# A change to a kernel

A Trainium2 kernel in raw Bass. Each change is traced through the code before it is run; then its result is given, and at the end why.

## The inputs

From the reference program:

~~~python
kernel_name = 'mk_perceiver_d1_seqx_r4_c85bb1'
~~~

The reference program's inputs, by name, type and shape:

~~~text
x: float32 [32, 64, 512]
ctx_2048: float32 [32, 256, 512]
mask_BxSx4224_bf0: bool [32, 64, 1056]
L0_xattn_wq: float32 [512, 512]
L0_xattn_wk: float32 [512, 512]
L0_xattn_wv: float32 [512, 512]
L0_xattn_wo: float32 [512, 512]
L0_attn_W_Q: float32 [16, 512, 128]
L0_attn_b_Q: float32 [16, 128]
L0_attn_W_K: float32 [16, 512, 128]
L0_attn_b_K: float32 [16, 128]
L0_attn_W_V: float32 [16, 512, 128]
L0_attn_b_V: float32 [16, 128]
L0_attn_W_O: float32 [16, 128, 512]
L0_attn_b_O: float32 [512]
L0_ffn_gate_up_packed: int32 [2816, 64]
L0_ffn_gate_up_scales: float16 [4, 2816]
L0_ffn_down_packed: int32 [512, 176]
L0_ffn_down_scales: float16 [11, 512]
~~~

## The kernel

This version passes the check below. Parts that the changes do not touch are left out, as marked.

~~~python
from contextlib import ExitStack
import concourse.bass as bass
from concourse import mybir
F32 = mybir.dt.float32
F16 = mybir.dt.float16
I32 = mybir.dt.int32
ALU = mybir.AluOpType
ACT = mybir.ActivationFunctionType
P = 128
B, S, D = 32, 64, 512
KV = 256
TOK = B * S
TILE = 512
NT = TOK // TILE
TT = TILE // P
KD = D // P
HEADS, DH = 16, 128
HALF = DH // 2
PAIRS = HEADS // 2
# ... lines 20 to 27 left out
XATTN_SCALE = float(D) ** -0.5
HEAD_SCALE = float(DH) ** -0.5
# ... lines 30 to 76 left out
    var, half, y, y2 = stat["var"], stat["half"], stat["y"], stat["y2"]
# ... lines 78 to 90 left out
    def done(ins, wait=True):
# ... lines 92 to 111 left out
        to, from_ = dst[:, i, :], src[:, i, :]
# ... lines 113 to 129 left out
NH = TOK // HALF_TILE
def xattn_phase(nc, psum, ident, x_rows, ctx_kv, ctx_t, wq, wk, wv, wo, identity, x1_rows, w_hi, w_lo, w_rows, xn, stat,
                head_weights, hqk_hi, hqk_lo):
    with ExitStack() as ctx:
        def sb(name, shape, dt):
            return ctx.enter_context(nc.sbuf_tensor("xa_" + name, shape, dt))
        def sem(name):
            return ctx.enter_context(nc.semaphore("xa_" + name))
        xt_hi, xt_lo = sb("xt_hi", [P, 2, KD, HALF_TILE], F16), sb("xt_lo", [P, 2, KD, HALF_TILE], F16)
        q_t, k_t = sb("q_t", [P, 2, KD, HALF_TILE], F32), sb("k_t", [P, 2, KD, HALF_TILE], F32)
        v_new = sb("v_new", [P, 2, D], F32)
        kv = sb("kv", [P, 2, 4, D], F32)
# ... lines 142 to 146 left out
        att = sb("att", [P, 2, D], F32)
        att_hi, att_lo = sb("att_hi", [P, 2, KD, P], F16), sb("att_lo", [P, 2, KD, P], F16)
        x1 = sb("x1", [P, 2, 2, D], F32)
        rows_loaded = [sem("rows0_loaded"), sem("rows1_loaded")]
        x_loaded, res_loaded = [sem("x0_loaded"), sem("x1_loaded")], [sem("res0_loaded"), sem("res1_loaded")]
        first_x1_loaded = sem("first_x1_loaded")
        kv_loaded, kv_t_loaded = [sem(f"kv{p}_loaded") for p in range(2)], [sem(f"kv_t{p}_loaded") for p in range(2)]
        w_hi_done, w_lo_done = sem("w_hi_done"), sem("w_lo_done")
        head_hi_done, head_lo_done = sem("head_hi_done"), sem("head_lo_done")
        ln_step, xn_ready, xt_hi_done = sem("ln_step"), sem("xn_ready"), sem("xt_hi_done")
        x1_ln_step, x1_ready = sem("x1_ln_step"), sem("x1_ready")
        top_found, low_top_ready = sem("top_found"), sem("low_top_ready")
        inv_ready, att_hi_done = sem("inv_ready"), sem("att_hi_done")
        identity_loaded, zeros_set = sem("identity_loaded"), sem("zeros_set")
        x1_stored = [sem("even_x1_stored"), sem("odd_x1_stored")]
        turn_x = [(("x", i), 6 + i) for i in range(2)]
        before = turn_x + [(("q", i), 2 + i) for i in range(2)] + [(("k", i), 6 + i) for i in range(2)] + \
# ... lines 164 to 178 left out
        def rows_of(tensor, first, n):
            return tensor[first:first + n, :].rearrange("(b p) d -> p b d", p=P)
# ... lines 181 to 184 left out
        def _(sp):
            def load_x(j):
                sp.dma_start(xn[:, 2 * (j % 2):2 * (j % 2) + 2, :], rows_of(x_rows, j * HALF_TILE, HALF_TILE)).then_inc(x_loaded[j % 2], 16)
            def load_weight(i, w):
                sp.dma_start(w_rows[:, i % 2, :].rearrange("p (b d) -> p b d", d=D), rows_of(w, 0, D)).then_inc(rows_loaded[i % 2], 16)
# ... lines 190 to 193 left out
            def load_residual(j):
                sp.dma_start(x1[:, j % 2, :, :], rows_of(x_rows, j * HALF_TILE, HALF_TILE)).then_inc(res_loaded[j % 2], 16)
# ... lines 196 to 215 left out
            for j in range(NH):
# ... lines 217 to 231 left out
                if j == NH - 2:
# ... lines 233 to 236 left out
                    sp.dma_start(xn[:, :, :], rows_of(x1_rows, 0, TILE)).then_inc(first_x1_loaded, 16)
# ... lines 238 to 245 left out
                for p in range(2):
                    banks.wait_moved(sp, j, ("out", p))
                    sp.dma_start(x1_rows[(2 * j + p) * P:(2 * j + p + 1) * P, :], x1[:, j % 2, p, :]).then_inc(x1_stored[j % 2], 16)
# ... lines 249 to 255 left out
        def _(pe):
# ... lines 257 to 281 left out
            def project_v(j, p):
# ... lines 283 to 286 left out
                banks.fills(three_passes(pe, psum_of(t, unit), xt(j, block_of(p)), weight(2, slice(0, D))), t, unit)
# ... lines 288 to 333 left out
            def project_out(j, p):
                unit = ("out", p)
                banks.wait_room(pe, j, unit)
                banks.fills(three_passes(pe, psum_of(j, unit), cols(att_hi[:, p, :, :], att_lo[:, p, :, :], slice(0, P)),
                                         weight(3, slice(0, D))), j, unit)
# ... lines 339 to 384 left out
        def _(act):
# ... lines 386 to 389 left out
            def weight_hi(w):
                act.wait_ge(rows_loaded[w % 2], 16 * (w // 2 + 1))
                for k in range(KD):
                    act.activation(w_hi[:, w * KD + k, :], w_rows[:, w % 2, k * D:(k + 1) * D], ACT.Copy, scale=WS).then_inc(w_hi_done, 1)
# ... lines 394 to 452 left out
        def _(dve):
# ... lines 454 to 463 left out
            def weight_lo(w):
                for k in range(KD):
                    dve.wait_ge(w_hi_done, w * KD + k + 1)
                    dve.scalar_tensor_tensor(w_lo[:, w * KD + k, :], w_rows[:, w % 2, k * D:(k + 1) * D], WS, w_hi[:, w * KD + k, :],
# ... lines 468 to 495 left out
            for j in range(NH):
# ... lines 497 to 510 left out
                elif last_tile:
                    dve.wait_ge(first_x1_loaded, 16)
                    layernorm(dve, 0, xn, xn, stat, x1_ln_step, x1_ready)
# ... lines 514 to 540 left out
                self.where[unit] = (bank, self.uses[s][bank])
                self.uses[s][bank] += 1
    def bank(self, unit):
        return self.where[unit][0]
    def earlier(self, runs, unit):
        bank, count = self.where[unit]
        for s, n in runs.items():
            if self.uses[s][bank]:
                count = n * self.uses[s][bank] + count
        return count
    def wait_room(self, pe, runs, unit):
        n = self.earlier(runs, unit)
        if not (isinstance(n, int) and n == 0):
            pe.wait_ge(self.moved[self.bank(unit)], n)
    def wait_filled(self, eng, runs, unit):
        eng.wait_ge(self.filled[self.bank(unit)], self.earlier(runs, unit) + 1)
    def wait_moved(self, eng, runs, unit):
        eng.wait_ge(self.moved[self.bank(unit)], self.earlier(runs, unit) + 1)
    def fills(self, ins, unit):
        ins.then_inc(self.filled[self.bank(unit)], 1)
    def moves(self, ins, unit):
        ins.then_inc(self.moved[self.bank(unit)], 1)
HEADS_SMALL = 6
WO_STEP = 4
MERGE_BANKS = (4, 0)
class Early:
    def __init__(self, hqk_hi, hqk_lo):
        flat = hqk_lo[:, :, :].rearrange("p a n -> p (a n)")
        at = [0]
        def take(n):
            at[0] += n
            return flat[:, at[0] - n:at[0]]
        half = HEADS // 2
        self.x2 = hqk_hi[:, :, :].rearrange("p a n -> p (a n)").bitcast(F32).rearrange("p (b d) -> p b d", d=D)
        self.second_z = tuple(take(half * TILE).rearrange("p (h t) -> p h t", t=TILE) for _ in range(2))
        self.b_o = take(2 * D).bitcast(F32)
        self.codes = take(2 * GU).bitcast(I32)
        self.gu_scale_f16 = take(KD * 2 * FB)
        self.shift = take(2).bitcast(I32)
class EarlySems:
    def __init__(self, nc, ctx):
        self.z_loaded = ctx.enter_context(nc.semaphore("early_z_loaded"))
        self.x1_loaded = ctx.enter_context(nc.semaphore("early_x1_loaded"))
        self.b_loaded = ctx.enter_context(nc.semaphore("early_b_loaded"))
        self.small_loaded = ctx.enter_context(nc.semaphore("early_small_loaded"))
        self.codes_loaded = ctx.enter_context(nc.semaphore("early_codes_loaded"))
def codes_of(gu_codes, g):
    words = gu_codes[WORDS * g:WORDS * (g + 1), :]
    return words.unsqueeze(0).broadcast_to([8, WORDS, GU])
def merge_heads(pe, out, z, wo_hi, wo_lo, half, at):
    z_hi, z_lo = z
    n = HEADS // 2
    for i in range(n):
        head = half * n + i
        pe.matmul(out, z_hi[:, i, at], wo_hi[:, head, :], start=(head == 0), stop=False)
        pe.matmul(out, z_hi[:, i, at], wo_lo[:, head, :], start=False, stop=False)
# ... lines 597 to 604 stand in the diff
    with ExitStack() as ctx:
        def sb(name, shape, dt):
            return ctx.enter_context(nc.sbuf_tensor("hd_" + name, shape, dt))
        def sem(name):
            return ctx.enter_context(nc.semaphore("hd_" + name))
        WIDE = HEADS * DH
        SEQS = TILE // S
        wv_hi, wv_lo = sb("wv_hi", [P, KD, WIDE], F16), sb("wv_lo", [P, KD, WIDE], F16)
        xt_hi, xt_lo = sb("xt_hi", [P, KD, TILE], F16), sb("xt_lo", [P, KD, TILE], F16)
        bias = sb("bias", [P, 2, 2, PAIRS], F32)
        bias_v = sb("bias_v", [P, HEADS], F32)
        cos, sin = sb("cos", [P, S], F32), sb("sin", [P, S], F32)
        mask = sb("mask", [P, S], F32)
        products = sb("products", [P, 2, 4, TILE], F32)
        rotated = sb("rotated", [P, 2, 2, TILE], F32)
        v = sb("v", [P, TT, 2 * DH], F32)
        probs = sb("probs", [P, SEQS, S], F32)
        probs_t = sb("probs_t", [P, 2, TT, P], F32)
        top, low_top = sb("top", [P, SEQS], F32), sb("low_top", [P, SEQS], F32)
        total, inv_total = sb("total", [P, SEQS], F32), sb("inv_total", [P, SEQS], F32)
        z_hi, z_lo = sb("z_hi", [P, 2, TILE], F16), sb("z_lo", [P, 2, TILE], F16)
        loaded = [sem("rows0_loaded"), sem("rows1_loaded")]
        w_hi_done, w_lo_done = sem("w_hi_done"), sem("w_lo_done")
        x_loaded, bias_scaled = sem("x_loaded"), sem("bias_scaled")
        wo_hi_done = sem("wo_hi_done")
        ln_step, xn_ready, xt_hi_done = sem("ln_step"), sem("xn_ready"), sem("xt_hi_done")
        rotated_done, pool_rotated = sem("rotated_done"), sem("pool_rotated")
        low_top_ready, exp_done, inv_done, probs_ready = sem("low_top_ready"), sem("exp_done"), sem("inv_done"), sem("probs_ready")
        zeros_set = sem("zeros_set")
        z_hi_done, first_z_loaded = sem("z_hi_done"), sem("first_z_loaded")
        banks = Sections(nc, ctx, "hd", {
            "turn": [(("x", k), k) for k in range(KD)],
            "proj": [(("q", 0), 0), (("q", 1), 1), (("k", 0), 2), (("k", 1), 3), (("v", 0), 6), (("v", 1), 7)],
            "att": [("scores", 4), ("probs", 5), (("z", 0), 0), (("z", 1), 1)],
            "last": [("last_scores", 2), ("last_probs", 3), (("last_z", 0), 0), (("last_z", 1), 1)] +
                    [(("merge", i), MERGE_BANKS[0] + i) for i in range(TT)],
        })
        def psum_of(unit):
            return psum[:, banks.bank(unit), :]
        def rows_of(first):
            return x1_rows[first:first + TILE, :].rearrange("(b p) d -> p b d", p=P)
        class Step:
# ... lines 647 to 653 stand in the diff
                self.runs_scores = {"att": a}
                self.runs_turn = {"turn": turns, "proj": a + 1, "att": a}
                self.turns_now = turns + 1 if turn_next else turns
                g = a + 1
                self.runs_proj = {"turn": self.turns_now, "proj": g, "att": a if att else 0}
                self.runs_z = {"turn": self.turns_now, "proj": g + 1 if proj else g, "att": a}
                self.scores, self.probs, self.z = "scores", "probs", "z"
                if not proj:
                    self.runs_scores = self.runs_z
                    self.scores, self.probs, self.z = "last_scores", "last_probs", "last_z"
        def for_each_step(step):
            step(Step(0, -1, att=False))
            def tile(t, last_tile):
                for pair in range(PAIRS):
                    ends = pair == PAIRS - 1
                    step(Step(t, pair, turn_next=ends and not last_tile, proj=not (ends and last_tile), last_tile=last_tile))
            for t in range(NT):
                tile(t, t == NT - 1)
        block = ctx.enter_context(nc.Block())
        @block.sync
        def _(sp):
            for dst, src in ((cos, rope_cos), (sin, rope_sin), (mask, causal)):
                sp.dma_start(dst[:, :], src).then_inc(small_loaded_z_stored, 16)
            for w, b in enumerate((b_q, b_k)):
                sp.dma_start(bias[:, w, :, :], b).then_inc(small_loaded_z_stored, 16)
            sp.dma_start(bias_v[:, :], b_v).then_inc(small_loaded_z_stored, 16)
            for k in range(2, KD):
                sp.wait_ge(w_lo_done, k - 1)
                sp.dma_start(w_rows[:, k % 2, :], head_weights[(2 * KD + k) * P:(2 * KD + k + 1) * P, :]).then_inc(loaded[k % 2], 16)
            def load_first_z():
                sp.wait_ge(w_lo_done, KD + NT)
                sp.wait_ge(small_loaded_z_stored, 16 * (HEADS_SMALL + 2 * ((NT - 1) * PAIRS + WO_STEP + 1)))
                for half in range(2):
                    sp.dma_start(first_z[half], z_of(z_scratch, half, 0, 0)).then_inc(first_z_loaded, 16)
            def load_for_merge(last_proj):
# ... lines 689 to 699 stand in the diff
            def step(s):
                if not s.att:
                    load_wo(0)
                    return
                if not s.proj:
                    load_for_merge({"turn": NT, "proj": s.a})
                if s.pair == 0 and not s.last_tile:
                    sp.wait_ge(xt_hi_done, s.t * KD + KD)
                    sp.dma_start(xn[:, :, :], rows_of(s.t * TILE + TILE)).then_inc(x_loaded, 16)
# ... lines 709 to 716 stand in the diff
                    else:
                        load_wo(s.t + 1)
            for_each_step(step)
        @block.gpsimd
        def _(pool):
            def step(s):
                if not s.proj:
                    return
                for w in range(2):
                    banks.wait_moved(pool, s.runs_proj, ("qk"[w], 1))
                    pool.tensor_tensor(rotated[0:HALF, w, 0, :], products[0:HALF, w, 0, :], products[0:HALF, w, 2, :], ALU.subtract)
                    pool.tensor_tensor(rotated[HALF:P, w, 1, :], products[HALF:P, w, 1, :], products[HALF:P, w, 3, :],
                                       ALU.add).then_inc(pool_rotated, 1)
            for_each_step(step)
        @block.tensor
        def _(pe):
            def turn_xn(runs, nth):
                if nth is not None:
                    pe.wait_ge(xn_ready, nth * TT)
                for k in range(KD):
                    banks.wait_room(pe, runs, ("x", k))
                    for i in range(TT):
                        last = pe.transpose(psum_of(("x", k))[:, i * P:(i + 1) * P], xn[:, i, k * P:(k + 1) * P], ident[:, :])
                    banks.fills(last, ("x", k))
            turn_xn({}, None)
            for k in range(KD):
                banks.wait_moved(pe, {}, ("x", k))
            xt = [(xt_hi[:, k, :], xt_lo[:, k, :]) for k in range(KD)]
            def project(s, w, half, turned=False):
                unit = ("qk"[w], half)
                banks.wait_room(pe, s.runs_proj, unit)
                pair = s.next_pair
                cols = slice(pair * DH + half * (WIDE // 2), pair * DH + half * (WIDE // 2) + DH)
                left = [(hqk_hi[:, w * KD + k, cols], hqk_lo[:, w * KD + k, cols]) for k in range(KD)]
                for k in range(KD):
                    if turned:
                        banks.wait_moved(pe, s.runs_turn, ("x", k))
                    last = three_passes(pe, psum_of(unit), left[k:k + 1], xt[k:k + 1], first=(k == 0), final=(k == KD - 1))
                banks.fills(last, unit)
            def merge_first(s, i):
                banks.wait_room(pe, s.runs_z, ("merge", i))
                merge_heads(pe, psum_of(("merge", i)), first_z, wo_hi, wo_lo, 0, slice(i * P, (i + 1) * P))
            def step(s):
                if s.turn_next:
                    turn_xn(s.runs_turn, s.turns)
                if s.att:
                    pe.wait_ge(rotated_done, s.a * 2 + 2)
                    pe.wait_ge(pool_rotated, s.a * 2 + 2)
                    if not s.proj:
                        banks.wait_room(pe, s.runs_scores, s.scores)
                    for n in range(SEQS):
                        cols = slice(n * S, (n + 1) * S)
                        for h in range(2):
                            last = pe.matmul(psum_of(s.scores)[h * S:(h + 1) * S, cols], rotated[:, 0, h, cols],
                                             rotated[:, 1, h, cols], start=True, stop=True, skip_group_check=True)
                    banks.fills(last, s.scores)
# ... lines 773 to 791 left out
                if s.att:
# ... lines 793 to 795 left out
                    for h in range(2):
                        unit = (s.z, h)
                        banks.wait_room(pe, s.runs_z, unit)
                        for i in range(TT):
                            last = pe.matmul(psum_of(unit)[:, i * P:(i + 1) * P], v[:, i, h * DH:(h + 1) * DH], probs_t[:, h, i, :],
# ... lines 801 to 807 left out
                if s.proj:
                    for half in range(2):
                        unit = ("v", half)
                        banks.wait_room(pe, s.runs_proj, unit)
                        pair_cols = slice(s.next_pair * (2 * DH), (s.next_pair + 1) * (2 * DH))
                        right = [(wv_hi[:, k, pair_cols], wv_lo[:, k, pair_cols]) for k in range(KD)]
                        for i in range(2):
                            cols = slice((2 * half + i) * P, (2 * half + i + 1) * P)
                            last = three_passes(pe, psum_of(unit)[:, i * 2 * DH:(i + 1) * 2 * DH],
# ... lines 817 to 820 left out
        def _(act):
# ... lines 822 to 830 left out
            def step(s):
                if s.turn_next:
                    first_halves(s.runs_turn)
                if s.att:
# ... lines 835 to 845 left out
                    for h in range(2):
                        banks.wait_filled(act, s.runs_z, (s.z, h))
                        if h == 0:
                            act.wait_ge(small_loaded_z_stored, s.a * 32 + 16 * HEADS_SMALL)
                        act.activation(z_hi[:, h, :], psum_of((s.z, h)), ACT.Identity,
                                       bias=bias_v[:, s.pair * 2 + h:s.pair * 2 + h + 1]).then_inc(z_hi_done, 1)
# ... lines 852 to 857 left out
                if s.pair == WO_STEP - 1:
# ... lines 859 to 865 left out
        def _(dve):
# ... lines 867 to 875 left out
            dve.wait_ge(small_loaded_z_stored, 16 * HEADS_SMALL)
# ... lines 877 to 883 left out
            def table(t):
                return t[:, :].unsqueeze(1).broadcast_to([P, TILE // S, S])
# ... lines 886 to 898 left out
            def while_exponentials_run(s):
                if s.pair in (1, 2, 3) and not s.last_tile:
                    if s.pair == 1:
                        dve.wait_ge(x_loaded, s.t * 16 + 16)
                    layernorm(dve, s.t, xn, xn, stat, ln_step, xn_ready, parts=(s.pair,))
                if s.pair == WO_STEP:
# ... lines 905 to 908 left out
            def step(s):
                if s.turn_next:
                    second_halves(s.runs_turn, s.turns)
                if s.att:
                    banks.wait_filled(dve, s.runs_scores, s.scores)
                    for n in range(SEQS):
                        last = dve.tensor_tensor_reduce(probs[:, n, :], psum_of(s.scores)[:, n * S:(n + 1) * S], mask[:, :], 1.0, LOWEST,
                                                        ALU.add, ALU.max, top[:, n:n + 1])
                    banks.moves(last, s.scores)
                    banks.wait_moved(dve, s.runs_scores, s.scores)
                    dve.tensor_scalar(low_top[:, :], top[:, :], -HEAD_SCALE, None, ALU.mult).then_inc(low_top_ready, 1)
                    while_exponentials_run(s)
                    dve.wait_ge(exp_done, s.a + 1)
                    dve.reciprocal(inv_total[:, :], total[:, :]).then_inc(inv_done, 1)
                    dve.wait_ge(inv_done, s.a + 1)
                    dve.tensor_tensor(probs[:, :, :], probs[:, :, :], inv_total[:, :].unsqueeze(2).broadcast_to([P, SEQS, S]),
                                      ALU.mult).then_inc(probs_ready, 1)
                if s.proj:
                    rotate(s, 0)
                    rotate(s, 1)
                if s.att:
                    for h in range(2):
                        dve.wait_ge(z_hi_done, s.a * 2 + (h + 1))
                        banks.moves(dve.scalar_tensor_tensor(z_lo[:, h, :], psum_of((s.z, h)), bias_v[:, s.pair * 2 + h:s.pair * 2 + h + 1],
                                                             z_hi[:, h, :], ALU.add, ALU.subtract), (s.z, h))
            for_each_step(step)
ZW_UNSCALE = 1.0 / (AS * WS)
FS = 2.0 ** 6
HS = 1.0 / FS
FP4_AS_F16 = 2.0 ** 14
GU = 2 * FF
WORDS_DOWN = FF // 8
WORDS = 16
WHOLE = P
REST = (WORDS_DOWN - WHOLE) // 16
def decode_fp4(dve, last, codes, sign, magnitude, shift):
    dve.tensor_scalar(sign, codes, 12 - shift, 0x8000, ALU.logical_shift_left, ALU.bitwise_and)
    if shift <= 9:
        last(dve.tensor_scalar(magnitude, codes, 9 - shift, 0x0E00, ALU.logical_shift_left, ALU.bitwise_and))
    else:
        last(dve.tensor_scalar(magnitude, codes, shift - 9, 0x0E00, ALU.logical_shift_right, ALU.bitwise_and))
    last(dve.tensor_tensor(sign, sign, magnitude, ALU.bitwise_or))
def merge_phase(nc, psum, z_scratch, x1_rows, wo_hi, wo_lo, gu_codes, down_codes, down_scales,
                first_z, z_stored, early, early_sems, xn, stat, gu, gu_scale, down_hi, down_lo):
    with ExitStack() as ctx:
        def sb(name, shape, dt):
            return ctx.enter_context(nc.sbuf_tensor("mg_" + name, shape, dt))
        def sem(name):
            return ctx.enter_context(nc.semaphore("mg_" + name))
        z_pairs, x2 = (first_z, early.second_z), early.x2
        codes = early.codes, down_hi[:, :, :].rearrange("p b d -> p (b d)").bitcast(I32)
        shift, gu_scale_f16 = early.shift, early.gu_scale_f16
        down_c = sb("down_c", [P, 1 + REST, D], I32)
        down_scale = sb("down_scale", [P, 1 + REST, D], F16)
        PIECE, HALF_DOWN = 352, D // 2
        sign, magnitude = sb("sign", [P, PIECE], I32), sb("magnitude", [P, PIECE], I32)
        value = sb("value", [P, 2, PIECE], F32)
        gu_loaded = [sem("gu0_loaded"), sem("gu1_loaded")]
        down_loaded, step, gu_decoded = sem("down_loaded"), sem("step"), sem("gu_decoded")
        hi_done, lo_done, value_ready = sem("hi_done"), sem("lo_done"), sem("value_ready")
        x1_loaded, x1_ready = sem("x1_loaded"), sem("x1_ready")
        z_loaded = [sem("z0_loaded"), sem("z1_loaded")]
        z_used = [sem("z0_used"), sem("z1_used")]
        merged, added, ln_step, xn_ready = sem("merged"), sem("added"), sem("ln_step"), sem("xn_ready")
        def bank_of(t, i):
            return MERGE_BANKS[t % 2] + i
        block = ctx.enter_context(nc.Block())
        gu_jobs = [(g, slice(c, c + PIECE)) for g in range(KD) for c in range(0, GU, PIECE)]
        jobs = []
        for j in range(8 + REST):
            row, bit = (0, 4 * j) if j < 8 else (j - 7, 0)
            for c in range(0, D, HALF_DOWN):
                at = slice(c, c + HALF_DOWN)
                jobs.append((down_c[:, row, at], bit, down_scale[:, row, at], down_hi[:, j, at], down_lo[:, j, at]))
        SMALL, DOWN_LOADS = 2, 1 + 8 + 2 * REST
        @block.sync
        def _(sp):
# ... lines 986 to 1021 stand in the diff
                pool.tensor_tensor(lo, value[:, n % 2, 0:hi.shape[-1]], hi, ALU.subtract).then_inc(lo_done, 1)
        @block.tensor
        def _(pe):
            for t in range(NT):
                for half in range(2):
                    if t == 0 and half == 0:
                        continue
                    if t == 0:
                        pe.wait_ge(early_sems.z_loaded, 32)
                    else:
                        pe.wait_ge(z_loaded[half], 32 * t)
                    for i in range(TT):
                        if half == 0 and t >= 2:
                            pe.wait_ge(added, (t - 2) * TT + (i + 1))
                        last = merge_heads(pe, psum[:, bank_of(t, i), :], z_pairs[half], wo_hi, wo_lo, half, slice(i * P, (i + 1) * P))
                        if half == 1 and i < TT - 1:
                            last.then_inc(merged, 1)
                    last.then_inc(z_used[half], 1)
        @block.scalar
        def _(act):
            for g in range(2, KD):
                act.wait_ge(gu_decoded, g - 1)
                act.dma_start(codes[g % 2], codes_of(gu_codes, g)).then_inc(gu_loaded[g % 2], 16)
            for n, (_, _, _, hi, _) in enumerate(jobs):
                act.wait_ge(value_ready, n + 1)
                act.activation(hi, value[:, n % 2, 0:hi.shape[-1]], ACT.Copy).then_inc(hi_done, 1)
        @block.vector
        def _(dve):
            steps = [0]
            def last(ins):
                steps[0] += 1
                ins.then_inc(step, 1)
                dve.wait_ge(step, steps[0])
            def decode_gu(job):
                g, at = gu_jobs[job]
                if job == 0:
                    dve.wait_ge(early_sems.small_loaded, 16 * SMALL)
                    dve.tensor_scalar(gu_scale[:, :], gu_scale_f16, 1.0, None, ALU.mult)
                if at.start == 0:
                    if g == 0:
                        dve.wait_ge(early_sems.codes_loaded, 16)
                    else:
                        dve.wait_ge(gu_loaded[g % 2], 16 * ((g + 1) // 2))
                    last(dve.tensor_scalar(codes[g % 2], codes[g % 2], shift[:, 0:1], None, ALU.logical_shift_right))
                decode_fp4(dve, last, codes[g % 2][:, at], sign[:, :], magnitude[:, :], 0)
                as_f16 = sign[:, :].bitcast(F16).rearrange("p (n two) -> p n two", two=2)[:, :, 0]
                decoded = dve.tensor_scalar(gu[:, g, at], as_f16, FP4_AS_F16, None, ALU.mult)
                if at.stop == GU:
                    decoded.then_inc(gu_decoded, 1)
                    dve.wait_ge(gu_decoded, g + 1)
                else:
                    last(decoded)
            def decode(job):
                if job == 0:
                    dve.wait_ge(down_loaded, 16 * DOWN_LOADS)
                    for q in range(REST):
                        last(dve.tensor_scalar(down_c[:, 1 + q, :], down_c[:, 1 + q, :], shift[:, 0:1], None, ALU.logical_shift_right))
# ... lines 1079 to 1088 left out
                as_f16 = sign[:, 0:w].bitcast(F16).rearrange("p (n two) -> p n two", two=2)[:, :, 0]
                dve.scalar_tensor_tensor(value[:, job % 2, 0:w], as_f16, FP4_AS_F16 * FS, scale, ALU.mult, ALU.mult).then_inc(value_ready, 1)
            def add(t, i):
                if i < TT - 1:
                    dve.wait_ge(merged, t * (TT - 1) + i + 1)
                else:
                    dve.wait_ge(z_used[1], t + 1)
                b = t * TT + i
                dve.wait_ge(x1_ready, b + 1)
                dve.scalar_tensor_tensor(x2[:, b, :], psum[:, bank_of(t, i), :], ZW_UNSCALE, x2[:, b, :], ALU.mult, ALU.add).then_inc(added, 1)
            pieces = len(gu_jobs) + len(jobs)
            share = -(-pieces // (NT * TT))
            for b in range(NT * TT):
# ... lines 1102 to 1107 left out
                if b == TT - 1:
                    dve.wait_ge(added, TT)
                    layernorm(dve, 0, x2[:, 0:TT, :], xn, stat, ln_step, xn_ready, by_code=True)
def ffn_phase(nc, psum, ident, x2, xn, stat, gu, gu_scale, down_hi, down_lo, h_hi, h_lo, result, out_rows):
    with ExitStack() as ctx:
        def sb(name, shape, dt):
            return ctx.enter_context(nc.sbuf_tensor("ff_" + name, shape, dt))
        def sem(name):
            return ctx.enter_context(nc.semaphore("ff_" + name))
        UNITS, SLOTS = 2 * FB, 5
        xt_hi, xt_lo = sb("xt_hi", [P, KD, TILE], F16), sb("xt_lo", [P, KD, TILE], F16)
        part = sb("part", [P, SLOTS, 2, TILE], F32)
        gate = sb("gate", [P, 2, TILE], F32)
        hidden = sb("hidden", [P, 2, TILE], F32)
        squares = sb("squares", [P, TT], F32)
        rms = {k: sb("rms_" + k, [P, TT], I32 if k == "half" else F32) for k in ("var", "half", "y", "y2")}
        ln_step, xn_ready, xt_hi_done, out_stored = sem("ln_step"), sem("xn_ready"), sem("xt_hi_done"), sem("out_stored")
        h_hi_done, h_lo_done = sem("h_hi_done"), sem("h_lo_done")
        squares_done, rms_step = sem("squares_done"), sem("rms_step")
        summed, silu_done, hidden_done = sem("summed"), sem("silu_done"), sem("hidden_done")
# ... lines 1128 to 1140 left out
        def _(sp):
            with nc.sync.Fori(0, NT) as t:
                for first, n in ((0, TT - 1), (TT - 1, 1)):
                    banks.wait_moved(sp, t, ("y", first + n - 1))
                    sp.nop(nofuse=True)
                    sp.dma_start(out_rows[bass.ds(t * TILE + first * P, n * P), :].rearrange("(b p) d -> p b d", p=P),
                                 result[:, first:first + n, :]).then_inc(out_stored, 16)
            sp.wait_ge(out_stored, 32 * NT)
        @block.gpsimd
        def _(pool):
            with nc.gpsimd.Fori(0, NT) as t:
# ... lines 1152 to 1162 left out
        def _(pe):
# ... lines 1164 to 1203 left out
            with nc.tensor.Fori(0, NT - 1) as t:
                tile(t, False)
            tile(NT - 1, True)
        @block.scalar
        def _(act):
# ... lines 1209 to 1251 left out
            with nc.scalar.Fori(0, NT - 1) as t:
                tile(t, False)
            tile(NT - 1, True)
        @block.vector
        def _(dve):
            def second_halves(t, nth):
                for k in range(KD):
                    dve.wait_ge(xt_hi_done, nth * KD + (k + 1))
                    banks.moves(dve.tensor_tensor(xt_lo[:, k, :], psum_of(t, ("x", k)), xt_hi[:, k, :], ALU.subtract), t, ("x", k))
            second_halves(None, 0)
            def tile(t, first_tile, last_tile):
                def scale_and_add(u):
                    for g in (2, 3):
                        banks.wait_filled(dve, t, (u, g))
                        banks.wait_moved(dve, t, (u, g - 2))
                        dve.nop(nofuse=True)
                        to = part[:, u % SLOTS, g - 2, :]
                        banks.moves(dve.scalar_tensor_tensor(to, psum_of(t, (u, g)), scale_of(u, g), to, ALU.mult, ALU.add), t, (u, g))
                def gated(b):
                    dve.wait_ge(summed, t * UNITS + (2 * b + 2))
                    dve.nop(nofuse=True)
                    if b >= 2:
                        dve.wait_ge(h_lo_done, t * FB + (b - 1))
                        dve.nop(nofuse=True)
                    dve.wait_ge(silu_done, t * FB + (b + 1))
                    dve.scalar_tensor_tensor(hidden[:, b % 2, :], part[:, (2 * b + 1) % SLOTS, 0, :], HS / XS, gate[:, b % 2, :],
                                             ALU.mult, ALU.mult).then_inc(hidden_done, 1)
                for b in range(FB + 1):
                    if b < FB:
                        scale_and_add(2 * b)
                        scale_and_add(2 * b + 1)
                    if b:
                        gated(b - 1)
                if not last_tile:
                    layernorm(dve, t, x2[:, bass.ds(t * TT + TT, TT), :], xn, stat, ln_step, xn_ready, by_code=True)
                    second_halves(t, t + 1)
                for part_, blocks in enumerate((range(TT - 1), range(TT - 1, TT))):
                    at = slice(blocks.start, blocks.stop)
                    dve.wait_ge(squares_done, t * TT + blocks.stop)
                    dve.nop(nofuse=True)
                    n = [part_ * RMS_STEPS]
                    def done(ins):
                        ins.then_inc(rms_step, 1)
                        n[0] += 1
                        dve.wait_ge(rms_step, t * (2 * RMS_STEPS) + n[0])
                    done(dve.tensor_scalar(rms["var"][:, at], squares[:, at], 1.0 / D, RMS_EPS, ALU.mult, ALU.add))
                    inverse_root(dve, {k: v[:, at] for k, v in rms.items()}, done)
                    if part_ == 0 and not first_tile:
                        dve.wait_ge(out_stored, t * 32)
                        dve.nop(nofuse=True)
                    for i in blocks:
                        banks.moves(dve.scalar_tensor_tensor(result[:, i, :], psum_of(t, ("y", i)), rms["y"][:, i:i + 1],
                                                             x2[:, bass.ds(t * TT + i, 1), :].rearrange("p a d -> p (a d)"),
                                                             ALU.mult, ALU.add), t, ("y", i))
            tile(0, True, False)
            with nc.vector.Fori(1, NT - 1) as t:
                tile(t, False, False)
            tile(NT - 1, False, True)
# ... lines 1310 to 1316 stand in the diff
        z_stored = ctx.enter_context(nc.semaphore("z_stored"))
        def sb(name, shape, dt):
            return ctx.enter_context(nc.sbuf_tensor(name, shape, dt))
        wo_hi, wo_lo = sb("wo_hi", [P, HEADS, D], F16), sb("wo_lo", [P, HEADS, D], F16)
        xn, stat = sb("xn", [P, TT, D], F32), stat_buffers(sb)
        w_rows = sb("w_rows", [P, 2, HEADS * DH], F32)
        first_z = tuple(w_rows[:, i, :].bitcast(F16).rearrange("p (h t) -> p h t", t=TILE) for i in range(2))
        hqk_hi, hqk_lo = sb("hqk_hi", [P, 2 * KD, HEADS * DH], F16), sb("hqk_lo", [P, 2 * KD, HEADS * DH], F16)
        early, early_sems = Early(hqk_hi, hqk_lo), EarlySems(nc, ctx)
        xattn_phase(nc, psum, ident, x.rearrange("b s d -> (b s) d"), ctx_2048, ctx_t, wq, wk, wv, wo,
                    identity, x1, wo_hi, wo_lo, w_rows, xn, stat, head_weights, hqk_hi, hqk_lo)
        heads_phase(nc, psum, ident, x1, xn, stat, head_weights, hqk_hi, hqk_lo, w_rows, b_q, b_k, b_v,
                    rope_cos, rope_sin, causal, w_o, wo_hi, wo_lo, z, first_z, z_stored,
                    early, early_sems, b_o, shifts, gu_scales, gu_codes)
        gu, gu_scale = sb("gu", [P, KD, GU], F16), sb("gu_scale", [P, 2 * FB * KD], F32)
        down_hi, down_lo = sb("down_hi", [P, FB, D], F16), sb("down_lo", [P, FB, D], F16)
        merge_phase(nc, psum, z, x1, wo_hi, wo_lo, gu_codes, down_codes, down_scales,
                    first_z, z_stored, early, early_sems, xn, stat, gu, gu_scale, down_hi, down_lo)
        flat = hqk_lo[:, :, :].rearrange("p a n -> p (a n)")
        h_hi, h_lo = (flat[:, i * FB * TILE:(i + 1) * FB * TILE].rearrange("p (b t) -> p b t", t=TILE) for i in range(2))
        result = w_rows[:, 0, :].rearrange("p (b d) -> p b d", d=D)
        ffn_phase(nc, psum, ident, early.x2, xn, stat, gu, gu_scale, down_hi, down_lo, h_hi, h_lo, result, out.rearrange("b s d -> (b s) d"))
_INS = ["x", "ctx_2048", "ctx_t", "L0_xattn_wq", "L0_xattn_wk", "L0_xattn_wv", "L0_xattn_wo",
        "head_weights", "L0_attn_b_Q", "L0_attn_b_K", "L0_attn_b_V", "L0_attn_W_O", "L0_attn_b_O",
        "L0_ffn_gate_up_packed", "L0_ffn_gate_up_scales", "L0_ffn_down_packed", "L0_ffn_down_scales"]
def _constants():
    import numpy as np
    at = np.arange(P)
    causal = np.where(at[None, :S] <= at[:, None] % S, 0.0, -1.0e30).astype(np.float32)
    inv_freq = (1.0 / np.float32(10000.0) ** (np.arange(0, DH, 2, dtype=np.float32) / np.float32(DH))).astype(np.float32)
    freqs = np.outer(inv_freq, np.arange(S, dtype=np.float32)).astype(np.float32)
    unscale = np.float32(1.0 / (XS * WS))
    rope = {f"rope_{f.__name__}": np.tile(f(freqs).astype(np.float32) * unscale, (2, 1)) for f in (np.cos, np.sin)}
    shifts = (4 * (at // 16)).astype(np.int32)[:, None]
    return {"identity": np.eye(P, dtype=np.float32), "causal": causal, **rope, "shifts": shifts}
def _hidden_order():
    import numpy as np
    at = np.arange(P)
    whole = [8 * at + j for j in range(8)]
    rest = [8 * (WHOLE + 16 * q + at % 16) + at // 16 for q in range(REST)]
    return np.concatenate(whole + rest)
def _laid_out(name, inputs):
    import numpy as np
    if name == "head_weights":
        return np.concatenate([_laid_out("L0_attn_W_" + kind, inputs) for kind in "QKV"])
    if name == "ctx_t":
        return np.asarray(inputs["ctx_2048"]).reshape(B // 2, 2, KV, KD, P).transpose(0, 4, 1, 3, 2)
    a = np.asarray(inputs[name])
    if name == "ctx_2048":
        return a.reshape(B // 2, 4, P, D).transpose(0, 2, 1, 3)
    if name.startswith("L0_xattn_w"):
        return a.T
    if name in ("L0_attn_W_Q", "L0_attn_W_K"):
        return a.reshape(HEADS, D, HALF, 2).transpose(1, 3, 0, 2).reshape(D, HEADS * DH)
    if name == "L0_attn_W_V":
        return a.transpose(1, 0, 2).reshape(D, HEADS * DH)
# ... lines 1373 to 1376 left out
    if name == "L0_attn_W_O":
        return a.transpose(1, 0, 2).reshape(DH, HEADS * D)
# ... lines 1379 to 1388 left out
def kernel(**inputs):
# ... lines 1390 to 1395 left out
    for name, a in [(n, _laid_out(n, inputs)) for n in _INS] + list(_constants().items()):
        a = _np.ascontiguousarray(a)
        arrays[f"in_{name}_dram"] = a
        args.append(nc.dram_tensor(f"in_{name}_dram", a.shape, _mybir.dt.from_np(a.dtype), kind="ExternalInput").ap())
    out = nc.dram_tensor("out_0_dram", (B, S, D), F32, kind="ExternalOutput").ap()
# ... lines 1401 to 1403 left out
~~~

## The check

Each version is built for the chip and then run in the instruction-level simulator with its race detector on. The run must end, and the outputs must be finite and agree with the reference within bounds. A version can fail by a data race, a semaphore race, a deadlock, NaN or inf, wrong values, a read of memory that it has not written, or a refusal by the build. The simulator fills memory that was never written with NaN and refuses most reads of bytes that still belong to an earlier tile.

## Change 1, to the kernel above

~~~diff
--- before.py
+++ after.py
@@ -597,8 +597,7 @@
         last = pe.matmul(out, z_lo[:, i, at], wo_hi[:, head, :], start=False, stop=(head == HEADS - 1))
     return last
 def z_of(z_scratch, hi_or_lo, half, t):
-    n = HEADS // 2
-    return z_scratch[hi_or_lo, half * n:(half + 1) * n, :, bass.ds(t * TILE, TILE)].rearrange("h d t -> d h t")
+    return z_scratch[hi_or_lo, t, half, :, :, :]
 def heads_phase(nc, psum, ident, x1_rows, xn, stat, head_weights, hqk_hi, hqk_lo, w_rows, b_q, b_k, b_v,
                 rope_cos, rope_sin, causal, w_o, wo_hi, wo_lo, z_scratch, first_z, small_loaded_z_stored,
                 early, early_sems, b_o, shifts, gu_scales, gu_codes):
@@ -647,7 +646,6 @@
             def __init__(self, t, pair, turn_next=False, att=True, proj=True, last_tile=False):
                 a, turns = t * PAIRS + pair, t + 1
                 self.a, self.t, self.pair, self.next_pair = a, t, pair, (pair + 1) % PAIRS
-                self.first_token = t * TILE
                 self.turn_next, self.att, self.proj = turn_next, att, proj
                 self.last_tile = last_tile
                 self.turns = turns
@@ -689,11 +687,12 @@
                 banks.wait_filled(sp, last_proj, ("k", 1))
                 for half in range(2):
                     sp.dma_start(early.second_z[half], z_of(z_scratch, half, 1, 0)).then_inc(early_sems.z_loaded, 16)
-                sp.dma_start(early.x2[:, 0:TT, :], rows_of(0)).then_inc(early_sems.x1_loaded, 16)
                 sp.dma_start(early.b_o, b_o.broadcast_to([P, D])).then_inc(early_sems.b_loaded, 16)
                 sp.dma_start(early.shift, shifts).then_inc(early_sems.small_loaded, 16)
                 sp.dma_start(early.gu_scale_f16, gu_scales).then_inc(early_sems.small_loaded, 16)
                 sp.dma_start(early.codes, codes_of(gu_codes, 0)).then_inc(early_sems.codes_loaded, 16)
+                for t in range(2):
+                    sp.dma_start(early.x2[:, t * TT:(t + 1) * TT, :], rows_of(t * TILE)).then_inc(early_sems.x1_loaded, 16)
             def load_wo(t):
                 sp.wait_ge(w_lo_done, t + KD)
                 sp.dma_start(w_rows[:, 0, :], w_o[:, t * (4 * D):(t + 1) * (4 * D)]).then_inc(loaded[0], 16)
@@ -709,8 +708,8 @@
                 for h in range(2):
                     banks.wait_moved(sp, s.runs_z, (s.z, h))
                 for half, z in enumerate((z_hi, z_lo)):
-                    sp.dma_start(z_scratch[half, s.pair * 2:s.pair * 2 + 2, :, s.first_token:s.first_token + TILE].rearrange("h d t -> d h t"),
-                                 z[:, :, :]).then_inc(small_loaded_z_stored, 16)
+                    n = 2 * s.pair % (HEADS // 2)
+                    sp.dma_start(z_scratch[half, s.t, 2 * s.pair // (HEADS // 2), :, n:n + 2, :], z[:, :, :]).then_inc(small_loaded_z_stored, 16)
                 if s.pair == WO_STEP:
                     if s.last_tile:
                         load_first_z()
@@ -986,36 +985,39 @@
             def load_z(t, half):
                 for hi_or_lo, z in enumerate(z_pairs[half]):
                     sp.dma_start(z, z_of(z_scratch, hi_or_lo, half, t)).then_inc(z_loaded[half], 16)
+            def load_down():
+                sp.dma_start(down_c[:, 0, :], down_codes[0:WHOLE, :]).then_inc(down_loaded, 16)
+                for g in range(8):
+                    sp.dma_start(down_scale[16 * g:16 * g + 16, 0, :], down_scales[g:g + 1, :].broadcast_to([16, D])).then_inc(down_loaded, 16)
+                for q in range(REST):
+                    words = down_codes[WHOLE + 16 * q:WHOLE + 16 * q + 16, :]
+                    sp.dma_start(down_c[:, 1 + q, :], words.unsqueeze(0).broadcast_to([8, 16, D])).then_inc(down_loaded, 16)
+                    sp.dma_start(down_scale[:, 1 + q, :], down_scales[8 + q:9 + q, :].broadcast_to([P, D])).then_inc(down_loaded, 16)
             def load_x1(t):
                 sp.dma_start(x2[:, t * TT:(t + 1) * TT, :],
                              x1_rows[t * TILE:(t + 1) * TILE, :].rearrange("(b p) d -> p b d", p=P)).then_inc(x1_loaded, 16)
             load_z(1, 0)
             sp.dma_start(codes[1], codes_of(gu_codes, 1)).then_inc(gu_loaded[1], 16)
-            load_x1(1)
-            sp.wait_ge(z_used[1], 1)
-            load_z(1, 1)
-            for t in range(2, NT):
-                load_x1(t)
-            sp.dma_start(down_c[:, 0, :], down_codes[0:WHOLE, :]).then_inc(down_loaded, 16)
-            for g in range(8):
-                sp.dma_start(down_scale[16 * g:16 * g + 16, 0, :], down_scales[g:g + 1, :].broadcast_to([16, D])).then_inc(down_loaded, 16)
-            for q in range(REST):
-                words = down_codes[WHOLE + 16 * q:WHOLE + 16 * q + 16, :]
-                sp.dma_start(down_c[:, 1 + q, :], words.unsqueeze(0).broadcast_to([8, 16, D])).then_inc(down_loaded, 16)
-                sp.dma_start(down_scale[:, 1 + q, :], down_scales[8 + q:9 + q, :].broadcast_to([P, D])).then_inc(down_loaded, 16)
-            for t in range(2, NT):
-                if t == NT - 1:
+            for t in range(1, NT - 1):
+                sp.wait_ge(z_used[1], t)
+                load_z(t, 1)
+                load_x1(t + 1)
+                if t == NT - 2:
                     sp.wait_ge(z_stored, 16 * (HEADS_SMALL + 2 * NT * PAIRS))
-                for half in range(2):
-                    sp.wait_ge(z_used[half], t - 1 + half)
-                    load_z(t, half)
+                sp.wait_ge(z_used[0], t)
+                load_z(t + 1, 0)
+                if t == 1:
+                    load_down()
+            sp.wait_ge(z_used[1], NT - 1)
+            load_z(NT - 1, 1)
         @block.gpsimd
         def _(pool):
             pool.wait_ge(early_sems.b_loaded, 16)
-            pool.wait_ge(early_sems.x1_loaded, 16)
             for b in range(NT * TT):
-                if b == TT:
-                    pool.wait_ge(x1_loaded, 16 * (NT - 1))
+                if b == 0:
+                    pool.wait_ge(early_sems.x1_loaded, 32)
+                if b % TT == 0 and b >= 2 * TT:
+                    pool.wait_ge(x1_loaded, 16 * (b // TT - 1))
                 pool.tensor_tensor(x2[:, b, :], x2[:, b, :], early.b_o, ALU.add).then_inc(x1_ready, 1)
             for n, (_, _, _, hi, lo) in enumerate(jobs):
                 pool.wait_ge(hi_done, n + 1)
@@ -1310,7 +1312,7 @@
 def whole_kernel(nc, x, ctx_2048, ctx_t, wq, wk, wv, wo, head_weights, b_q, b_k, b_v, w_o, b_o, gu_codes, gu_scales, down_codes,
                  down_scales, identity, causal, rope_cos, rope_sin, shifts, out):
     x1 = nc.dram_tensor("x1_scratch", (TOK, D), F32).ap()
-    z = nc.dram_tensor("z_scratch", (2, HEADS, DH, TOK), F16).ap()
+    z = nc.dram_tensor("z_scratch", (2, NT, 2, DH, HEADS // 2, TILE), F16).ap()
     with ExitStack() as ctx:
         psum = ctx.enter_context(nc.psum_tensor("psum", [P, 8, 512], F32))
         ident = ctx.enter_context(nc.sbuf_tensor("ident", [P, P], F32))
~~~

### Trace

1. The diff, in order.
 - `z_of` indexes the scratch `[hi_or_lo, t, half, :, :, :]` instead of slicing and rearranging.
 - `self.first_token` leaves `Step`.
 - `load_for_merge` moves the x1 load to the end and makes it two loads, into x2 blocks 0–3 and 4–7, both on `early_sems.x1_loaded`.
 - The z store indexes `[half, s.t, 2*pair//8, :, n:n+2, :]`.
 - In the merge phase, sync gains `load_down` and a new loop that interleaves `load_z`, `load_x1` and `load_down` (semaphores `z_used`, `z_loaded`, `x1_loaded`, `down_loaded`, `z_stored`).
 - The pool's waits become `early_sems.x1_loaded` 32 and stepped `x1_loaded` values.
 - `z_scratch` becomes (2, NT, 2, DH, 8, TILE).

2. Do writer and reader of z agree? TOK = 2048, so NT = 4, TT = 4, PAIRS = 8, HEADS // 2 = 8. Pair 0 gives half 0, n = 0. Pair 3 gives 6 // 8 = 0, n = 6. Pair 4 gives 8 // 8 = 1, n = 0. Pair 7 gives half 1, n = 6. Each slice is [128, 2, 512], the shape of `z[:, :, :]`. The reader gets [128, 8, 512], the shape of `first_z[i]` and `second_z[i]`. Head 8·half + i is what `merge_heads` pairs with `z_hi[:, i, at]`. The layouts agree. The printed store was the user of `first_token`, and it no longer reads it.

3. Are the early x1 loads safe over hqk_hi? x2 is hqk_hi viewed as 16 blocks of 512 F32. Blocks 4–7 are 8 KiB in the q half, the rows w = 0, k = 2 and 3. `banks.wait_filled(sp, last_proj, ("k", 1))` comes before every load there; the passing code already overwrites q and k weights of hqk_lo behind it. The Trainium skill states that matmuls start and complete in program order, so a fill on the last k projection covers the earlier q matmuls, if q is issued first; the issuing lines are left out. Both loads are met together by `early_sems.x1_loaded, 32`, the sum of both. That closes it, and the pool's `b == 0` wait covers blocks 0–7.

4. The merge loop runs t = 1, 2. First come `load_z(1, 0)` and codes[1]; `first_z` was last read by `merge_first` in the heads block, and the merge PE skips t = 0, half 0.
 - t = 1: wait `z_used[1]` ≥ 1 (t = 0, half 1 read), `load_z(1,1)`, `load_x1(2)`, wait `z_used[0]` ≥ 1 (t = 1, half 0 read), `load_z(2,0)`, `load_down()`.
 - t = 2: wait `z_used[1]` ≥ 2, `load_z(2,1)`, `load_x1(3)`, wait `z_stored`, wait `z_used[0]` ≥ 2, `load_z(3,0)`.
 - After: wait `z_used[1]` ≥ 3, `load_z(3,1)`.
 Each overwrite follows the last reader of that half. `z_loaded[half]` stands at 32, 64, 96 for t = 1, 2, 3, as `pe.wait_ge(z_loaded[half], 32 * t)` asks, and consecutive pairs of loads are separated by the `z_used` wait, which itself follows the previous 32·t wait. No mixed count arises on `z_loaded`.

5. Is z for t = 2 written before `load_z(2, 0)`? `load_first_z` waits 16·(6 + 2·29), issued after the pair 4 stores of the last tile, so all 29 pairs, including every pair of t ≤ 2, have landed. For t = 3 the full 16·(6 + 64) wait precedes both t = 3 loads. Closed.

6. Can it deadlock? PE at t = 2 waits `added` ≥ 1..4, which needs x1 blocks 0–3; at t = 3 it needs `added` ≥ 5..8, blocks 4–7. Both sets come from the early loads, with no dependence on merge sync. Block 8 needs `load_x1(2)`, issued after `z_used[1]` ≥ 1; block 12 needs `load_x1(3)`, issued after `z_used[1]` ≥ 2. Neither waits on its own consumers. No cycle is seen.

7. `load_down` issues 1 + 8 + 2·REST loads, equal to `DOWN_LOADS`; the DVE waits for all of them at once. `down_c` and `down_scale` have no reader before that. Moving it earlier is harmless.

8. The pool's stepped waits: `if b % TT == 0 and b >= 2 * TT: pool.wait_ge(x1_loaded, 16 * (b // TT - 1))`. At b = 8 it waits for 16, at b = 12 for 32. The increments are `load_x1(2)` (+16) and `load_x1(3)` (+16), on one semaphore. The removed wait asked for 16·(NT − 1) = 48, the sum of all its loads. Can `load_x1(3)` be in flight before `load_x1(2)` has landed, or before the pool's 16 is met?

9. Between the two issues sync waits only `z_used[0]` ≥ 1 and `z_used[1]` ≥ 2. Those come from PE at t = 1, halves 0 and 1. PE there waits for `z_loaded[0]` 32 and `z_loaded[1]` 32; the `added` wait applies only from `t >= 2`. So nothing in the chain follows from x1 blocks 8–11 landing, nor from the pool passing b = 8. Sync itself never waits on `x1_loaded` or `x1_ready`.

10. Does the shared sync queue order them? The Trainium skill's DMA page says that a DMA counts its semaphore up by each of the SDMA engines it uses, that completion is not FIFO per issuing engine, and that with two DMAs in flight on one semaphore, a wait for the first's total can be met by early increments of the second while the first is incomplete. Both transfers here are 128 partitions, k = 16. So the wait for 16 can be met by, say, 15 increments of `load_x1(2)` and one of `load_x1(3)`. The pool would then add `b_o` to rows of block 8 still being written.

11. Do other stepped waits in the kernel show the same habit? They are split by parity (`rows_loaded`, `x_loaded`, `res_loaded`, `gu_loaded`, `x1_stored`) or wait for a full total (`small_loaded`, `down_loaded`). The stepped `x1_loaded` wait stands apart: one semaphore, two unordered DMAs, an intermediate value. In practice the interleaved matmuls probably separate the loads in time, so the values may come out right, but the ordering is absent.

12. Weighing: layout, z reuse, early x1 loads and down loads close. What stays open is `x1_loaded` ≥ 16 at b = 8, which increments of `load_x1(2)` and `load_x1(3)` can jointly meet. It does not rest on a particular schedule for a detector that judges ordering. The resulting data race on x2 blocks 8–11 is its consequence, so the semaphore race is expected to be the first report.

Verdict before the run: it fails with a semaphore race (chance of passing: 17 in 100).

### Result

The version failed with a semaphore race.

~~~text
SemaphoreRace: SP (I-10276) increments semaphore 193:mg_x1_loaded from 16 to 32 and is not ordered after Pool (I-10297)'s wait for it >= 16, which can be met by SP (I-10254) (incremented it to 16) and also by this update: on hardware the wait may pass after either.
~~~

## Trying a fix

Step 10 of the trace found it. I-10276 is `load_x1(3)`, which raises `mg_x1_loaded` from 16 to 32; I-10254 is `load_x1(2)`; I-10297 is the pool's wait at `b == 8`. The repair must order the second load after the first one's 16 counts.

~~~diff
--- before.py
+++ after.py
@@ -1002,4 +1002,6 @@
                 sp.wait_ge(z_used[1], t)
                 load_z(t, 1)
+                if t > 1:
+                    sp.wait_ge(x1_loaded, 16 * (t - 1))
                 load_x1(t + 1)
                 if t == NT - 2:
~~~

At t = 2 sync now waits for `x1_loaded` ≥ 16, which only `load_x1(2)` can supply, before it issues `load_x1(3)`. The second increment therefore follows those that the pool's wait counts. The first load depends on no later sync instruction, so no cycle arises, and no semaphore or count is added. The full-total, `z_loaded` and `z_used` waits look ordered; the remaining risk is another fault hidden in the early loads or left-out lines. Chance of passing: 88 in 100.

The patched version passed the check.

The pass confirms that the one added wait removes the report; the patched version was not run on a chip. The patch cures the fault, giving up the overlap of the two x1 loads and holding sync's later loads behind that wait. "The repair must order the second load after the first one's 16 counts" is too strong: ordering it after Pool's wait, or separate semaphores, would also serve.

## Why change 1 failed

The deciding rule is in the message: an increment that a `>=` wait did not count, but that can also help to meet it, has to be ordered after that wait, or after the increments it counted. The Trainium skill's DMA page gives the hardware ground. A chip could add `early.b_o` to part of blocks 8 to 11 before their x1 rows land; no run shown produced such a wrong sum. Before the change, one wait for 48 needed all three loads in full.

The trace in hindsight. Steps 8 to 10 decided it, and they hold. Step 11 is false where it says the other stepped waits "are split by parity" or "wait for a full total": the heads phase has one `x_loaded` waited for at `s.t * 16 + 16`, `small_loaded_z_stored` is waited for at `s.a * 32 + 16 * HEADS_SMALL`, and the ffn phase has one `out_stored` at `t * 32`. Step 7 is loose where it says "Moving it earlier": the down loads now precede `load_x1(3)`, but they follow `z_used[0]` ≥ 1 and `load_z(2, 0)`, which they did not follow before, so against those they come later; the closing itself stands. Step 3 rests partly on left-out issuing lines for q before k. The pass of the patched version is consistent with the closings on z layout, z reuse and the early loads in the simulator.

To carry over. Where several DMAs share one semaphore and a wait asks for less than their sum, as when one wait for the sum is split into stepped waits, check that each later DMA's issue is ordered after the wait for the earlier value, or after the earlier DMA's full count; otherwise the increments of two loads in flight can meet it together.
